# A change to a kernel

A Trainium2 kernel in raw Bass. Each change is traced through the code before it is run; then its result is given, and at the end why.

## The inputs

From the reference program:

~~~python
kernel_name = 'mk_dlrm_tower_d1_rec_r8_26dd7d'
~~~

The reference program's inputs, by name, type and shape:

~~~text
r_dense_features: float32 [512, 128]
ids: int32 [512, 26]
tbl_0: float32 [1250, 128]
tbl_1: float32 [1250, 128]
tbl_2: float32 [12500, 128]
tbl_3: float32 [1000, 128]
tbl_4: float32 [1000, 128]
tbl_5: float32 [1250, 128]
tbl_6: float32 [125000, 128]
tbl_7: float32 [1250, 128]
tbl_8: float32 [1000, 128]
tbl_9: float32 [1250, 128]
tbl_10: float32 [1000, 128]
tbl_11: float32 [1000, 128]
tbl_12: float32 [1250, 128]
tbl_13: float32 [12500, 128]
tbl_14: float32 [1000, 128]
tbl_15: float32 [1250, 128]
tbl_16: float32 [12500, 128]
tbl_17: float32 [1000, 128]
tbl_18: float32 [12500, 128]
tbl_19: float32 [1000, 128]
tbl_20: float32 [1000, 128]
tbl_21: float32 [12500, 128]
tbl_22: float32 [12500, 128]
tbl_23: float32 [12500, 128]
tbl_24: float32 [1000, 128]
tbl_25: float32 [1000, 128]
W_top1: float32 [607, 512]
b_top1: float32 [512]
W_top2: float32 [512, 256]
b_top2: float32 [256]
W_top3: float32 [256, 1]
~~~

## The kernel

This version passes the check below.

~~~python
from contextlib import ExitStack
import numpy as np
import concourse.bass as bass
from concourse import mybir
ALU = mybir.AluOpType
ACT = mybir.ActivationFunctionType
F32 = mybir.dt.float32
F32R = mybir.dt.float32r
BF16 = mybir.dt.bfloat16
I32 = mybir.dt.int32
P = 128
B = 512
D = 128
F = 26
N = F + 1
NPAD = 32
TILES = B // P
BANK = 512
H1, H2 = 512, 256
M1, M2 = H1 // P, H2 // P
ONEHOT_TABLES = [4, 10, 11, 19, 20, 24, 25, 3, 8, 14]
LOOKUP_FROM = [0] * 8 + [P, 2 * P]
V = 1000
CH = 8
CH_V = CH - 1
VP = V // CH
VP_A = VP // 16 * 16
NOH = len(ONEHOT_TABLES)
WHOLE = LOOKUP_FROM.count(0)
TABLE_RING = 4
WORK_RING = 2
ROWS_RING = 3
def is_gathered(f, t):
    return f not in ONEHOT_TABLES or t * P < LOOKUP_FROM[ONEHOT_TABLES.index(f)]
GATHERED = [f for f in range(F) if is_gathered(f, 0)]
SOURCES = [[f + 1 for f in GATHERED if is_gathered(f, t)] for t in range(TILES)]
GROUPS = [(t, s[i:i + 4]) for t, s in enumerate(SOURCES) for i in range(0, len(s), 4)]
GROUPS[-1:] = [(TILES - 1, GROUPS[-1][1][:-1]), (TILES - 1, GROUPS[-1][1][-1:])]
AFTER_LOOKUP = [[], [0], [1], [2], [3], [4], [5], [6, 7], [8], [9, 10]]
IN_MIDDLE = [[11], [14], [16]]
AT_END = [[12, 13], [15], [17, 18]]
ORDER = sum(AFTER_LOOKUP, [])
for _t in range(TILES - 1):
    ORDER += IN_MIDDLE[_t] + AT_END[_t]
assert ORDER == list(range(len(GROUPS)))
GROUPS_UP_TO = [sum(t <= tile for t, _ in GROUPS) for tile in range(TILES)]
WARM_UP = 14
HIGH, LOW = PARTS = range(2)
TRI = 3
TRIANGLE = []
_at = 0
for _i in range(0, N, TRI):
    TRIANGLE.append((_i, N - 1 - _i, _at))
    _at += TRI * (N - 1 - _i)
ZC = -(-_at // P)
ZUSED = _at
FIRST_COPIES = sum(at < P for _, _, at in TRIANGLE)
FIRST_ROWS = FIRST_COPIES * TRI
BY_VECTOR = len(TRIANGLE) - 2
def runs(features):
    out = []
    for slot, n in enumerate(features):
        if out and out[-1][1] + out[-1][2] == n:
            out[-1][2] += 1
        else:
            out.append([slot, n, 1])
    return out
def weight_rows():
    first_row = [D + sum(N - 1 - a for a in range(i)) for i in range(N)]
    out = []
    for i, length, at in TRIANGLE:
        for u in range(TRI):
            row, z, left = first_row[i + u], at + u * length, N - 1 - (i + u)
            if out and out[-1][0] + out[-1][2] == row and out[-1][1] + out[-1][2] == z:
                out[-1][2] += left
            elif left > 0:
                out.append([row, z, left])
    cut = []
    for row, z, left in out:
        while left:
            k = min(left, P - z % P)
            cut.append((row, z, k))
            row, z, left = row + k, z + k, left - k
    return cut
def build(nc, dense_by_column, ids, ids_by_table, tables, w1, b1, w2, b2, w3, identity, table_rows, out):
    with ExitStack() as ctx:
        def sb(name, shape, dt):
            return ctx.enter_context(nc.sbuf_tensor(name, shape, dt))
        def sem(name):
            return ctx.enter_context(nc.semaphore(name))
        ident_sb = sb("ident_sb", [P, P], F32)
        row_id = sb("row_id", [P, CH], F32)
        minus_row_id = sb("minus_row_id", [P, 1], F32)
        distance = sb("distance", [VP, B], F32)
        ident = ident_sb[:, :]
        zeros = sb("zeros", [P, BANK], BF16)
        ids_sb = sb("ids_sb", [P, TILES, F], I32)
        dense_sb = sb("dense_sb", [D, B], F32)
        rows_sb = sb("rows_sb", [P, ROWS_RING, len(GATHERED), D], F32)
        xt = sb("xt", [P, B, N], F32)
        table_sb = sb("table_sb", [VP, TABLE_RING, CH * D], F32)
        parts_sb = [sb(f"part{i}_sb", [VP, WORK_RING, CH * D], F32R) for i in PARTS]
        idrow = sb("idrow", [P, TABLE_RING, B], I32)
        onehot = sb("onehot", [VP, WORK_RING, CH, B], F32R)
        zz = sb("zz", [P, N + 1, NPAD], F32)
        z = sb("z", [P, ZC * P], F32)
        zt = sb("zt", [P, 2, ZC, P], F32)
        h1 = sb("h1", [P, 2, M1, P], F32)
        h2 = sb("h2", [P, TILES, M2, P], F32)
        w1z = sb("w1z", [P, ZC, H1], F32)
        w1d = sb("w1d", [P, 3, H1], F32)
        w2_sb = sb("w2_sb", [P, M1, H2], F32)
        w3_sb = sb("w3_sb", [P, M2], F32)
        b1_sb = sb("b1_sb", [P, M1], F32)
        b2_sb = sb("b2_sb", [P, M2], F32)
        y_sb = sb("y_sb", [P, P], F32)
        def bank(name, banks=1):
            return ctx.enter_context(nc.psum_tensor(name, [P, banks, BANK], F32))
        ps_a = bank("ps_a", 2)
        ps_rows = bank("ps_rows", 2)
        ps_gram = bank("ps_gram", 2)
        ps_z = bank("ps_z")
        ps_h2 = bank("ps_h2")
        SPB = NPAD // 2
        ids_landed = sem("ids_landed")
        ident_landed = sem("ident_landed")
        row_id_landed = sem("row_id_landed")
        dense_landed = sem("dense_landed")
        w1d_landed = sem("w1d_landed")
        w1z_landed = sem("w1z_landed")
        layers_landed = sem("layers_landed")
        idrow_landed = [sem(f"idrow_landed{i}") for i in range(TABLE_RING)]
        table_landed = [sem(f"table_landed{i}") for i in range(TABLE_RING)]
        group_landed = [sem(f"group_landed{g}") for g in range(len(GROUPS))]
        zeros_ready = sem("zeros_ready")
        w1z_zeroed = sem("w1z_zeroed")
        gram_zeroed = sem("gram_zeroed")
        w1d_summed = sem("w1d_summed")
        onehot_ready = sem("onehot_ready")
        last_onehot_ready = sem("last_onehot_ready")
        dense_copied = sem("dense_copied")
        row_id_negated = sem("row_id_negated")
        distance_ready = sem("distance_ready")
        part_ready = [sem(f"part{i}_ready") for i in PARTS]
        lookup_done = sem("lookup_done")
        lookup_copied = sem("lookup_copied")
        group_turned = sem("group_turned")
        group_copied = sem("group_copied")
        gram_done = sem("gram_done")
        blocks_turned = sem("blocks_turned")
        first_chunk_packed = sem("first_chunk_packed")
        triangle_packed = sem("triangle_packed")
        z_turned = sem("z_turned")
        z_copied = sem("z_copied")
        h1_done = sem("h1_done")
        h1_low_ready = sem("h1_low_ready")
        h1_high_ready = sem("h1_high_ready")
        h2_done = sem("h2_done")
        h2_ready = sem("h2_ready")
        y_done = sem("y_done")
        y_copied = sem("y_copied")
        stored = sem("stored")
        def diagonal(i, length):
            flat, step = zz[:, :, :].rearrange("p m n -> p (m n)"), NPAD + 1
            first = i * step + 1
            return flat[:, first:first + TRI * step].rearrange("p (r l) -> p r l", r=TRI)[:, :, 0:length]
        def z_bank(t, c):
            return ps_rows[:, 0, :] if t == TILES - 1 and c == 0 else ps_z[:, 0, :]
        def h2_block(t, m):
            return ps_rows[:, 1, 0:P] if t == TILES - 1 and m == M2 - 1 else ps_h2[:, 0, m * P:(m + 1) * P]
        def y_row(t):
            return ps_h2[NPAD * t:NPAD * t + 1, 0, H2:H2 + P]
        W1Z = weight_rows()
        block = ctx.enter_context(nc.Block())
        @block.sync
        def _(sp):
            def load_table(h):
                s, f = h % TABLE_RING, ONEHOT_TABLES[h]
                if h >= TABLE_RING:
                    sp.wait_ge(lookup_done, h - TABLE_RING + 1)
                sp.dma_start(idrow[:, s, :], ids_by_table[f:f + 1, :].to_broadcast([P, B])).then_inc(idrow_landed[s], 16)
                rows = tables[f].rearrange("(p c) d -> p (c d)", c=CH)
                sp.dma_start(table_sb[0:VP_A, s, :], rows[0:VP_A, :]).then_inc(table_landed[s], 16)
                sp.dma_start(table_sb[VP_A:VP, s, :], rows[VP_A:VP, :]).then_inc(table_landed[s], 16)
            sp.dma_start(ids_sb[:, :, :], ids.rearrange("(t p) f -> p t f", p=P)).then_inc(ids_landed, 16)
            sp.dma_start(row_id[:, :], table_rows).then_inc(row_id_landed, 16)
            load_table(0)
            sp.dma_start(ident_sb[:, :], identity).then_inc(ident_landed, 16)
            sp.dma_start(dense_sb[:, :], dense_by_column).then_inc(dense_landed, 16)
            for h in range(1, TABLE_RING):
                load_table(h)
            sp.wait_ge(w1z_zeroed, 1)
            per_table = -(-len(W1Z) // (NOH - TABLE_RING))
            for h in range(TABLE_RING, NOH):
                load_table(h)
                if h == TABLE_RING:
                    sp.dma_start(w1d[:, 0, :], w1[0:D, :]).then_inc(w1d_landed, 16)
                    sp.dma_start(w1d[:, 1, :], w1[w1.shape[0] - D:, :]).then_inc(w1d_landed, 16)
                first = (h - TABLE_RING) * per_table
                for row, at, count in W1Z[first:first + per_table]:
                    sp.dma_start(w1z[at % P:at % P + count, at // P, :], w1[row:row + count, :]).then_inc(w1z_landed, 16)
            sp.dma_start(w2_sb[:, :, :], w2.rearrange("(m p) n -> p m n", p=P)).then_inc(layers_landed, 16)
            with nc.allow_non_contiguous_dma(reason="biases and the last layer's weights: a value per partition"):
                sp.dma_start(w3_sb[:, :], w3.rearrange("(m p) o -> p (m o)", p=P)).then_inc(layers_landed, 16)
                sp.dma_start(b1_sb[:, :], b1.rearrange("(m p) -> p m", p=P)).then_inc(layers_landed, 16)
                sp.dma_start(b2_sb[:, :], b2.rearrange("(m p) -> p m", p=P)).then_inc(layers_landed, 16)
            sp.wait_ge(y_copied, TILES)
            sp.dma_start(out.rearrange("(t p) o -> t (o p)", p=P), y_sb[0:P:NPAD, :]).then_inc(stored, 16)
            sp.wait_ge(stored, 16)
        @block.gpsimd
        def _(pool):
            pool.wait_ge(ids_landed, 16)
            for g, (t, features) in enumerate(GROUPS):
                if t >= ROWS_RING and t != GROUPS[g - 1][0]:
                    pool.wait_ge(group_turned, GROUPS_UP_TO[t - ROWS_RING])
                for n in features:
                    f = n - 1
                    pool.indirect_dma_start(
                        rows_sb[:, t % ROWS_RING, GATHERED.index(f), :], None, tables[f],
                        bass.IndirectOffsetOnAxis(ids_sb[:, t, f:f + 1], 0),
                    ).then_inc(group_landed[g], 16)
        @block.tensor
        def _(pe):
            def lookup(h):
                w, lo = h % WORK_RING, LOOKUP_FROM[h]
                if h >= 2:
                    pe.wait_ge(lookup_copied, h - 1)
                for part in PARTS:
                    pe.wait_ge(part_ready[part], h + 1)
                    for c in range(CH):
                        if part == HIGH and c < CH_V:
                            pe.wait_ge(onehot_ready, CH_V * h + c + 1)
                        elif part == HIGH:
                            pe.wait_ge(last_onehot_ready, h + 1)
                        last = pe.matmul(ps_a[:, h % 2, lo:], parts_sb[part][:, w, c * D:(c + 1) * D],
                                         onehot[:, w, c, lo:], start=(part == HIGH and c == 0),
                                         stop=(part == LOW and c == CH - 1))
                last.then_inc(lookup_done, 1)
            def turn_group(g):
                t, features = GROUPS[g]
                if g >= 2:
                    pe.wait_ge(group_copied, g - 1)
                if g == 0:
                    pe.wait_ge(ident_landed, 16)
                pe.wait_ge(group_landed[g], 16 * len(features))
                for slot, n in enumerate(features):
                    last = pe.transpose(ps_rows[:, g % 2, slot * P:(slot + 1) * P],
                                        rows_sb[:, t % ROWS_RING, GATHERED.index(n - 1), :], ident)
                last.then_inc(group_turned, 1)
            def gram(t, half):
                if half == 0:
                    pe.wait_ge(group_copied, GROUPS_UP_TO[t])
                    pe.wait_ge(lookup_copied, sum(lo < (t + 1) * P for lo in LOOKUP_FROM))
                    if t == 0:
                        pe.wait_ge(dense_copied, 1)
                        pe.wait_ge(gram_zeroed, 1)
                    else:
                        pe.wait_ge(blocks_turned, t)
                for s in range(SPB):
                    for j in range(P // NPAD):
                        x = xt[:, t * P + j * NPAD + half * SPB + s, :]
                        last = pe.matmul(ps_gram[j * NPAD:j * NPAD + N, half, s * N:(s + 1) * N], x, x,
                                         start=True, stop=True)
                if half == 1:
                    last.then_inc(gram_done, 1)
            def turn_z(t, chunks):
                if t < TILES - 1:
                    pe.wait_ge(triangle_packed, t + 1)
                elif 0 in chunks:
                    pe.wait_ge(first_chunk_packed, 1)
                else:
                    pe.wait_ge(triangle_packed, t + 2)
                if t:
                    pe.wait_ge(z_copied, t)
                for c in chunks:
                    last = pe.transpose(z_bank(t, c)[:, c * P:(c + 1) * P], z[:, c * P:(c + 1) * P], ident)
                last.then_inc(z_turned, 1)
            def layer1_dense(t):
                if t == 0:
                    pe.wait_ge(w1d_summed, 1)
                    pe.wait_ge(lookup_copied, NOH)
                else:
                    pe.wait_ge(h1_low_ready, t)
                    pe.wait_ge(h1_high_ready, t)
                for m in range(M1):
                    pe.matmul(ps_a[:, m // 2, (m % 2) * P:(m % 2 + 1) * P], w1d[:, 2, m * P:(m + 1) * P],
                              dense_sb[:, t * P:(t + 1) * P], start=(m % 2 == 0), stop=False, skip_group_check=True)
            def layer1_pairs(t, k, chunks=range(ZC)):
                if k == 0:
                    if t == 0:
                        pe.wait_ge(w1z_landed, 16 * len(W1Z))
                    pe.wait_ge(z_copied, t + 1 + (t == TILES - 1 and ZC - 1 in chunks))
                for m in range(2 * k, 2 * k + 2):
                    for c in chunks:
                        last = pe.matmul(ps_a[:, k, (m % 2) * P:(m % 2 + 1) * P], w1z[:, c, m * P:(m + 1) * P],
                                         zt[:, t % 2, c, :], start=False, stop=(c == ZC - 1), skip_group_check=True)
                if ZC - 1 in chunks:
                    last.then_inc(h1_done, 1)
            def layer2(t, half):
                if half == 0:
                    pe.wait_ge(layers_landed, 64)
                    if t:
                        pe.wait_ge(h2_ready, M2 * t)
                pe.wait_ge(h1_high_ready if half else h1_low_ready, t + 1)
                for k in range(half * M1 // 2, (half + 1) * M1 // 2):
                    for m in range(M2):
                        last = pe.matmul(ps_h2[:, 0, m * P:(m + 1) * P], w2_sb[:, k, m * P:(m + 1) * P], h1[:, t % 2, k, :],
                                         start=(k == 0 and m == 0), stop=(k == M1 - 1), skip_group_check=True)
                if half:
                    last.then_inc(h2_done, 1)
            def layer2_last():
                t = TILES - 1
                pe.wait_ge(y_copied, t)
                for half, ready in enumerate((h1_low_ready, h1_high_ready)):
                    pe.wait_ge(ready, t + 1)
                    for m in range(M2):
                        for k in range(half * M1 // 2, (half + 1) * M1 // 2):
                            last = pe.matmul(h2_block(t, m), w2_sb[:, k, m * P:(m + 1) * P], h1[:, t % 2, k, :],
                                             start=(k == 0), stop=(k == M1 - 1))
                        if half:
                            last.then_inc(h2_done, 1)
            def layer3(tiles):
                for k in range(M2):
                    if tiles[-1] == TILES - 1:
                        pe.wait_ge(h2_ready, M2 * (TILES - 1) + k + 1)
                    elif k == 0:
                        pe.wait_ge(h2_ready, M2 * (tiles[-1] + 1))
                    for t in tiles:
                        last = pe.matmul(y_row(t), w3_sb[:, k:k + 1], h2[:, t, k, :],
                                         start=(k == 0), stop=(k == M2 - 1))
                last.then_inc(y_done, 1)
            pe.wait_ge(zeros_ready, 1)
            for _ in range(WARM_UP):
                pe.matmul(ps_z[:, 0, :], zeros[:, 0:P], zeros[:, :], start=True, stop=True)
            for h in range(WHOLE):
                lookup(h)
                for g in AFTER_LOOKUP[h]:
                    turn_group(g)
            for half in range(2):
                gram(0, half)
            for h in range(WHOLE, NOH):
                lookup(h)
                for g in AFTER_LOOKUP[h]:
                    turn_group(g)
            turn_z(0, range(ZC))
            layer1_dense(0)
            for t in range(TILES - 2):
                gram(t + 1, 0)
                layer1_pairs(t, 0)
                for g in IN_MIDDLE[t]:
                    turn_group(g)
                layer1_pairs(t, 1)
                gram(t + 1, 1)
                layer2(t, 0)
                layer2(t, 1)
                for g in AT_END[t]:
                    turn_group(g)
                turn_z(t + 1, range(ZC))
                layer1_dense(t + 1)
            t = TILES - 2
            layer1_pairs(t, 0)
            for g in IN_MIDDLE[t]:
                turn_group(g)
            layer1_pairs(t, 1)
            for g in AT_END[t][:-1]:
                turn_group(g)
            layer2(t, 0)
            turn_group(AT_END[t][-1])
            layer2(t, 1)
            t = TILES - 1
            for half in range(2):
                gram(t, half)
            layer1_dense(t)
            turn_z(t, range(1))
            layer3(range(TILES - 1))
            layer1_pairs(t, 0, range(1))
            turn_z(t, range(1, ZC))
            layer1_pairs(t, 1, range(1))
            layer1_pairs(t, 0, range(1, ZC))
            layer1_pairs(t, 1, range(1, ZC))
            layer2_last()
            layer3([t])
        @block.vector
        def _(dve):
            dve.memset(zeros[:, :], 0.0).then_inc(zeros_ready, 1)
            dve.memset(w1z[:, :, :], 0.0).then_inc(w1z_zeroed, 1)
            dve.memset(ps_gram[:, :, 0:SPB * N], 0.0).then_inc(gram_zeroed, 1)
            dve.wait_ge(row_id_landed, 16)
            def prepare_lookup(h):
                s, w = h % TABLE_RING, h % WORK_RING
                dve.wait_ge(idrow_landed[s], 16 * (h // TABLE_RING + 1))
                if h >= WORK_RING:
                    dve.wait_ge(lookup_done, h - WORK_RING + 1)
                for c in range(CH_V):
                    dve.tensor_scalar(onehot[:, w, c, LOOKUP_FROM[h]:], idrow[0:VP, s, LOOKUP_FROM[h]:],
                                      row_id[0:VP, c:c + 1], None, ALU.is_equal).then_inc(onehot_ready, 1)
                dve.wait_ge(part_ready[HIGH], h + 1)
                dve.tensor_tensor(parts_sb[LOW][:, w, :], table_sb[:, s, :], parts_sb[HIGH][:, w, :].bitcast(F32),
                                  ALU.subtract).then_inc(part_ready[LOW], 1)
            for h in range(NOH):
                prepare_lookup(h)
            dve.memset(z[:, ZUSED:], 0.0)
            dve.wait_ge(w1d_landed, 32)
            dve.tensor_tensor(w1d[:, 2, :], w1d[:, 0, :], w1d[:, 1, :], ALU.add).then_inc(w1d_summed, 1)
            for t in range(TILES):
                dve.wait_ge(gram_done, t + 1)
                if t:
                    dve.wait_ge(triangle_packed, t)
                blocks = ps_gram[:, :, 0:SPB * N].rearrange("p k (s m) -> p m k s", m=N)
                if t < TILES - 1:
                    dve.transpose(zz[:, 0:N, :], blocks).then_inc(blocks_turned, 1)
                    dve.wait_ge(blocks_turned, t + 1)
                else:
                    dve.transpose(zz[:, 0:FIRST_ROWS, :], blocks[:, 0:FIRST_ROWS]).then_inc(blocks_turned, 1)
                    dve.transpose(zz[:, FIRST_ROWS:N, :], blocks[:, FIRST_ROWS:N]).then_inc(blocks_turned, 1)
                    dve.wait_ge(blocks_turned, t + 2)
                if t:
                    dve.wait_ge(z_turned, t)
                for i, length, at in TRIANGLE if t < TILES - 1 else TRIANGLE[FIRST_COPIES:BY_VECTOR]:
                    last = dve.tensor_copy(
                        z[:, at:at + TRI * length].rearrange("p (r l) -> p r l", r=TRI),
                        diagonal(i, length))
                last.then_inc(triangle_packed, 1)
                dve.wait_ge(h1_done, 2 * (t + 1))
                if t == 0:
                    dve.wait_ge(layers_landed, 64)
                if t >= 2:
                    dve.wait_ge(h2_done, t - 1)
                for m in range(M1 // 2, M1):
                    last = dve.tensor_scalar(h1[:, t % 2, m, :], ps_a[:, 1, (m % 2) * P:(m % 2 + 1) * P],
                                             b1_sb[:, m:m + 1], 0.0, ALU.add, ALU.max)
                last.then_inc(h1_high_ready, 1)
        @block.scalar
        def _(act):
            def round_table(h):
                s, w = h % TABLE_RING, h % WORK_RING
                act.wait_ge(table_landed[s], 32 * (h // TABLE_RING + 1))
                if h >= WORK_RING:
                    act.wait_ge(lookup_done, h - WORK_RING + 1)
                act.copy(parts_sb[HIGH][:, w, :], table_sb[:, s, :]).then_inc(part_ready[HIGH], 1)
            def last_onehot(h):
                s, w, lo = h % TABLE_RING, h % WORK_RING, LOOKUP_FROM[h]
                act.wait_ge(idrow_landed[s], 16 * (h // TABLE_RING + 1))
                if h == 0:
                    act.wait_ge(row_id_negated, 1)
                else:
                    act.wait_ge(last_onehot_ready, h)
                act.activation(distance[:, lo:], idrow[0:VP, s, lo:], ACT.Abs, bias=minus_row_id[0:VP, :]) \
                   .then_inc(distance_ready, 1)
                if h >= WORK_RING:
                    act.wait_ge(lookup_done, h - WORK_RING + 1)
                act.wait_ge(distance_ready, h + 1)
                act.activation(onehot[:, w, CH - 1, lo:], distance[:, lo:], ACT.Relu, bias=1.0, scale=-1.0) \
                   .then_inc(last_onehot_ready, 1)
            def copy_lookup(h):
                act.wait_ge(lookup_done, h + 1)
                lo = LOOKUP_FROM[h]
                act.copy(xt[:, lo:, ONEHOT_TABLES[h] + 1], ps_a[:, h % 2, lo:]).then_inc(lookup_copied, 1)
            def copy_group(g):
                t, features = GROUPS[g]
                act.wait_ge(group_turned, g + 1)
                for slot, n, count in runs(features):
                    last = act.copy(
                        xt[:, t * P:(t + 1) * P, n:n + count],
                        ps_rows[:, g % 2, slot * P:(slot + count) * P].rearrange("p (n b) -> p b n", n=count))
                last.then_inc(group_copied, 1)
            def pack_triangle(copies, turned, packed):
                act.wait_ge(blocks_turned, turned)
                act.wait_ge(z_turned, TILES - 1)
                for i, length, at in copies:
                    last = act.copy(z[:, at:at + TRI * length].rearrange("p (r l) -> p r l", r=TRI),
                                    diagonal(i, length))
                last.then_inc(packed, 1)
            def copy_z(t, chunks=range(ZC)):
                first, count = chunks[0], len(chunks)
                act.wait_ge(z_turned, t + 1 + (first > 0))
                if t >= 2:
                    act.wait_ge(h1_done, 2 * (t - 1))
                act.copy(zt[:, t % 2, first:first + count, :],
                         z_bank(t, first)[:, first * P:(first + count) * P].rearrange("p (c b) -> p c b", c=count)) \
                   .then_inc(z_copied, 1)
            def relu1_low(t):
                act.wait_ge(h1_done, 2 * t + 1)
                if t == 0:
                    act.wait_ge(layers_landed, 64)
                if t >= 2:
                    act.wait_ge(h2_done, t - 1)
                for m in range(M1 // 2):
                    last = act.activation(h1[:, t % 2, m, :], ps_a[:, 0, m * P:(m + 1) * P], ACT.Relu, bias=b1_sb[:, m:m + 1])
                last.then_inc(h1_low_ready, 1)
            def relu2(t):
                for m in range(M2):
                    act.wait_ge(h2_done, t + 1 + (m if t == TILES - 1 else 0))
                    act.activation(h2[:, t, m, :], h2_block(t, m), ACT.Relu, bias=b2_sb[:, m:m + 1]) \
                       .then_inc(h2_ready, 1)
            def copy_y(t):
                act.wait_ge(y_done, 2 if t == TILES - 1 else 1)
                act.copy(y_sb[NPAD * t:NPAD * t + 1, :], y_row(t)).then_inc(y_copied, 1)
            act.wait_ge(row_id_landed, 16)
            act.mul(minus_row_id[:, :], row_id[:, CH - 1:CH], -1.0).then_inc(row_id_negated, 1)
            for h in range(WORK_RING):
                last_onehot(h)
                round_table(h)
            act.wait_ge(dense_landed, 16)
            act.copy(xt[:, :, 0], dense_sb[:, :]).then_inc(dense_copied, 1)
            for h in range(NOH):
                copy_lookup(h)
                if h + WORK_RING < NOH:
                    round_table(h + WORK_RING)
                    last_onehot(h + WORK_RING)
                for g in AFTER_LOOKUP[h]:
                    copy_group(g)
            copy_z(0)
            for t in range(TILES - 2):
                relu1_low(t)
                for g in IN_MIDDLE[t]:
                    copy_group(g)
                relu2(t)
                for g in AT_END[t]:
                    copy_group(g)
                copy_z(t + 1)
            t = TILES - 2
            relu1_low(t)
            for g in IN_MIDDLE[t] + AT_END[t]:
                copy_group(g)
            relu2(t)
            pack_triangle(TRIANGLE[:FIRST_COPIES], TILES, first_chunk_packed)
            copy_z(t + 1, range(1))
            pack_triangle(TRIANGLE[BY_VECTOR:], TILES + 1, triangle_packed)
            copy_z(t + 1, range(1, ZC))
            for t in range(TILES - 1):
                copy_y(t)
            t = TILES - 1
            relu1_low(t)
            relu2(t)
            copy_y(t)
_INPUTS = ["ids"] + [f"tbl_{f}" for f in range(F)] + ["W_top1", "b_top1", "W_top2", "b_top2", "W_top3"]
def kernel(**inputs):
    import concourse.bacc as bacc
    from concourse.bass_utils import run_bass_kernel_spmd
    nc = bacc.Bacc("TRN2", target_bir_lowering=False, num_devices=1)
    arrays = {name: np.ascontiguousarray(inputs[name]) for name in _INPUTS}
    arrays["dense_by_column"] = np.ascontiguousarray(np.asarray(inputs["r_dense_features"]).T)
    arrays["ids_by_table"] = np.ascontiguousarray(np.asarray(inputs["ids"]).T)
    arrays["identity"] = np.eye(P, dtype=np.float32)
    arrays["table_rows"] = np.arange(P * CH, dtype=np.float32).reshape(P, CH)
    a = {name: nc.dram_tensor(name, x.shape, mybir.dt.from_np(x.dtype), kind="ExternalInput").ap()
         for name, x in arrays.items()}
    out = nc.dram_tensor("y", (B, 1), F32, kind="ExternalOutput").ap()
    build(nc, a["dense_by_column"], a["ids"], a["ids_by_table"], [a[f"tbl_{f}"] for f in range(F)],
          a["W_top1"], a["b_top1"], a["W_top2"], a["b_top2"], a["W_top3"], a["identity"], a["table_rows"], out)
    result = run_bass_kernel_spmd(nc, [arrays], core_ids=[0])
    return result.results[0]["y"]
~~~

## The check

Each version is built for the chip and then run in the instruction-level simulator with its race detector on. The run must end, and the outputs must be finite and agree with the reference within bounds. A version can fail by a data race, a semaphore race, a deadlock, NaN or inf, wrong values, a read of memory that it has not written, or a refusal by the build. The simulator fills memory that was never written with NaN and refuses most reads of bytes that still belong to an earlier tile.

## Change 1, to the kernel above

~~~diff
--- before.py
+++ after.py
@@ -106,14 +106,15 @@
         z = sb("z", [P, ZC * P], F32)
         zt = sb("zt", [P, 2, ZC, P], F32)
         h1 = sb("h1", [P, 2, M1, P], F32)
-        h2 = sb("h2", [P, TILES, M2, P], F32)
+        relu2_w3 = sb("relu2_w3", [P, H2], F32)
         w1z = sb("w1z", [P, ZC, H1], F32)
         w1d = sb("w1d", [P, 3, H1], F32)
         w2_sb = sb("w2_sb", [P, M1, H2], F32)
-        w3_sb = sb("w3_sb", [P, M2], F32)
+        w3_sb = sb("w3_sb", [P, H2], F32)
         b1_sb = sb("b1_sb", [P, M1], F32)
-        b2_sb = sb("b2_sb", [P, M2], F32)
-        y_sb = sb("y_sb", [P, P], F32)
+        b2_sb = sb("b2_sb", [1, H2], F32)
+        ones = sb("ones", [1, P], F32)
+        y_sb = sb("y_sb", [P, TILES], F32)
         def bank(name, banks=1):
             return ctx.enter_context(nc.psum_tensor(name, [P, banks, BANK], F32))
         ps_a = bank("ps_a", 2)
@@ -156,9 +157,8 @@
         h1_low_ready = sem("h1_low_ready")
         h1_high_ready = sem("h1_high_ready")
         h2_done = sem("h2_done")
-        h2_ready = sem("h2_ready")
-        y_done = sem("y_done")
-        y_copied = sem("y_copied")
+        ones_ready = sem("ones_ready")
+        y_ready = sem("y_ready")
         stored = sem("stored")
         def diagonal(i, length):
             flat, step = zz[:, :, :].rearrange("p m n -> p (m n)"), NPAD + 1
@@ -166,10 +166,8 @@
             return flat[:, first:first + TRI * step].rearrange("p (r l) -> p r l", r=TRI)[:, :, 0:length]
         def z_bank(t, c):
             return ps_rows[:, 0, :] if t == TILES - 1 and c == 0 else ps_z[:, 0, :]
-        def h2_block(t, m):
-            return ps_rows[:, 1, 0:P] if t == TILES - 1 and m == M2 - 1 else ps_h2[:, 0, m * P:(m + 1) * P]
-        def y_row(t):
-            return ps_h2[NPAD * t:NPAD * t + 1, 0, H2:H2 + P]
+        def h2_rows(t):
+            return ps_h2[:, 0, 0:H2]
         W1Z = weight_rows()
         block = ctx.enter_context(nc.Block())
         @block.sync
@@ -201,12 +199,15 @@
                     sp.dma_start(w1z[at % P:at % P + count, at // P, :], w1[row:row + count, :]).then_inc(w1z_landed, 16)
             sp.dma_start(w2_sb[:, :, :], w2.rearrange("(m p) n -> p m n", p=P)).then_inc(layers_landed, 16)
             with nc.allow_non_contiguous_dma(reason="biases and the last layer's weights: a value per partition"):
-                sp.dma_start(w3_sb[:, :], w3.rearrange("(m p) o -> p (m o)", p=P)).then_inc(layers_landed, 16)
                 sp.dma_start(b1_sb[:, :], b1.rearrange("(m p) -> p m", p=P)).then_inc(layers_landed, 16)
-                sp.dma_start(b2_sb[:, :], b2.rearrange("(m p) -> p m", p=P)).then_inc(layers_landed, 16)
-            sp.wait_ge(y_copied, TILES)
-            sp.dma_start(out.rearrange("(t p) o -> t (o p)", p=P), y_sb[0:P:NPAD, :]).then_inc(stored, 16)
-            sp.wait_ge(stored, 16)
+            sp.dma_start(w3_sb[:, :], w3.rearrange("n o -> o n").to_broadcast([P, H2])).then_inc(layers_landed, 16)
+            sp.dma_start(b2_sb[:, :], b2.rearrange("(o n) -> o n", o=1)).then_inc(layers_landed, 16)
+            with nc.allow_non_contiguous_dma(reason="the result: a value per partition"):
+                for first, count in ((0, TILES - 1), (TILES - 1, 1)):
+                    sp.wait_ge(y_ready, first + count)
+                    sp.dma_start(out[first * P:(first + count) * P, :].rearrange("(t p) o -> p (t o)", p=P),
+                                 y_sb[:, first:first + count]).then_inc(stored, 16)
+            sp.wait_ge(stored, 32)
         @block.gpsimd
         def _(pool):
             pool.wait_ge(ids_landed, 16)
@@ -296,39 +297,19 @@
                                          zt[:, t % 2, c, :], start=False, stop=(c == ZC - 1), skip_group_check=True)
                 if ZC - 1 in chunks:
                     last.then_inc(h1_done, 1)
+            def layer2_bias(t):
+                if t == 0:
+                    pe.wait_ge(layers_landed, 64)
+                    pe.wait_ge(ones_ready, 1)
+                if t:
+                    pe.wait_ge(y_ready, t)
+                pe.matmul(h2_rows(t), ones[:, :], b2_sb[:, :], start=True, stop=False)
             def layer2(t, half):
-                if half == 0:
-                    pe.wait_ge(layers_landed, 64)
-                    if t:
-                        pe.wait_ge(h2_ready, M2 * t)
                 pe.wait_ge(h1_high_ready if half else h1_low_ready, t + 1)
                 for k in range(half * M1 // 2, (half + 1) * M1 // 2):
-                    for m in range(M2):
-                        last = pe.matmul(ps_h2[:, 0, m * P:(m + 1) * P], w2_sb[:, k, m * P:(m + 1) * P], h1[:, t % 2, k, :],
-                                         start=(k == 0 and m == 0), stop=(k == M1 - 1), skip_group_check=True)
+                    last = pe.matmul(h2_rows(t), h1[:, t % 2, k, :], w2_sb[:, k, :], start=False, stop=(k == M1 - 1))
                 if half:
                     last.then_inc(h2_done, 1)
-            def layer2_last():
-                t = TILES - 1
-                pe.wait_ge(y_copied, t)
-                for half, ready in enumerate((h1_low_ready, h1_high_ready)):
-                    pe.wait_ge(ready, t + 1)
-                    for m in range(M2):
-                        for k in range(half * M1 // 2, (half + 1) * M1 // 2):
-                            last = pe.matmul(h2_block(t, m), w2_sb[:, k, m * P:(m + 1) * P], h1[:, t % 2, k, :],
-                                             start=(k == 0), stop=(k == M1 - 1))
-                        if half:
-                            last.then_inc(h2_done, 1)
-            def layer3(tiles):
-                for k in range(M2):
-                    if tiles[-1] == TILES - 1:
-                        pe.wait_ge(h2_ready, M2 * (TILES - 1) + k + 1)
-                    elif k == 0:
-                        pe.wait_ge(h2_ready, M2 * (tiles[-1] + 1))
-                    for t in tiles:
-                        last = pe.matmul(y_row(t), w3_sb[:, k:k + 1], h2[:, t, k, :],
-                                         start=(k == 0), stop=(k == M2 - 1))
-                last.then_inc(y_done, 1)
             pe.wait_ge(zeros_ready, 1)
             for _ in range(WARM_UP):
                 pe.matmul(ps_z[:, 0, :], zeros[:, 0:P], zeros[:, :], start=True, stop=True)
@@ -351,6 +332,7 @@
                     turn_group(g)
                 layer1_pairs(t, 1)
                 gram(t + 1, 1)
+                layer2_bias(t)
                 layer2(t, 0)
                 layer2(t, 1)
                 for g in AT_END[t]:
@@ -364,6 +346,7 @@
             layer1_pairs(t, 1)
             for g in AT_END[t][:-1]:
                 turn_group(g)
+            layer2_bias(t)
             layer2(t, 0)
             turn_group(AT_END[t][-1])
             layer2(t, 1)
@@ -372,17 +355,18 @@
                 gram(t, half)
             layer1_dense(t)
             turn_z(t, range(1))
-            layer3(range(TILES - 1))
+            layer2_bias(t)
             layer1_pairs(t, 0, range(1))
             turn_z(t, range(1, ZC))
             layer1_pairs(t, 1, range(1))
             layer1_pairs(t, 0, range(1, ZC))
             layer1_pairs(t, 1, range(1, ZC))
-            layer2_last()
-            layer3([t])
+            for half in range(2):
+                layer2(t, half)
         @block.vector
         def _(dve):
             dve.memset(zeros[:, :], 0.0).then_inc(zeros_ready, 1)
+            dve.memset(ones[:, :], 1.0).then_inc(ones_ready, 1)
             dve.memset(w1z[:, :, :], 0.0).then_inc(w1z_zeroed, 1)
             dve.memset(ps_gram[:, :, 0:SPB * N], 0.0).then_inc(gram_zeroed, 1)
             dve.wait_ge(row_id_landed, 16)
@@ -402,6 +386,12 @@
             dve.memset(z[:, ZUSED:], 0.0)
             dve.wait_ge(w1d_landed, 32)
             dve.tensor_tensor(w1d[:, 2, :], w1d[:, 0, :], w1d[:, 1, :], ALU.add).then_inc(w1d_summed, 1)
+            def layer3(t):
+                dve.wait_ge(h2_done, t + 1)
+                if t:
+                    dve.wait_ge(y_ready, t)
+                dve.scalar_tensor_tensor(relu2_w3[:, :], h2_rows(t), 0.0, w3_sb[:, :], ALU.max, ALU.mult,
+                                         accum_out=y_sb[:, t:t + 1]).then_inc(y_ready, 1)
             for t in range(TILES):
                 dve.wait_ge(gram_done, t + 1)
                 if t:
@@ -421,6 +411,8 @@
                         z[:, at:at + TRI * length].rearrange("p (r l) -> p r l", r=TRI),
                         diagonal(i, length))
                 last.then_inc(triangle_packed, 1)
+                if 0 < t < TILES - 1:
+                    layer3(t - 1)
                 dve.wait_ge(h1_done, 2 * (t + 1))
                 if t == 0:
                     dve.wait_ge(layers_landed, 64)
@@ -430,6 +422,8 @@
                     last = dve.tensor_scalar(h1[:, t % 2, m, :], ps_a[:, 1, (m % 2) * P:(m % 2 + 1) * P],
                                              b1_sb[:, m:m + 1], 0.0, ALU.add, ALU.max)
                 last.then_inc(h1_high_ready, 1)
+                if t >= TILES - 2:
+                    layer3(t)
         @block.scalar
         def _(act):
             def round_table(h):
@@ -488,14 +482,6 @@
                 for m in range(M1 // 2):
                     last = act.activation(h1[:, t % 2, m, :], ps_a[:, 0, m * P:(m + 1) * P], ACT.Relu, bias=b1_sb[:, m:m + 1])
                 last.then_inc(h1_low_ready, 1)
-            def relu2(t):
-                for m in range(M2):
-                    act.wait_ge(h2_done, t + 1 + (m if t == TILES - 1 else 0))
-                    act.activation(h2[:, t, m, :], h2_block(t, m), ACT.Relu, bias=b2_sb[:, m:m + 1]) \
-                       .then_inc(h2_ready, 1)
-            def copy_y(t):
-                act.wait_ge(y_done, 2 if t == TILES - 1 else 1)
-                act.copy(y_sb[NPAD * t:NPAD * t + 1, :], y_row(t)).then_inc(y_copied, 1)
             act.wait_ge(row_id_landed, 16)
             act.mul(minus_row_id[:, :], row_id[:, CH - 1:CH], -1.0).then_inc(row_id_negated, 1)
             for h in range(WORK_RING):
@@ -515,7 +501,6 @@
                 relu1_low(t)
                 for g in IN_MIDDLE[t]:
                     copy_group(g)
-                relu2(t)
                 for g in AT_END[t]:
                     copy_group(g)
                 copy_z(t + 1)
@@ -523,17 +508,13 @@
             relu1_low(t)
             for g in IN_MIDDLE[t] + AT_END[t]:
                 copy_group(g)
-            relu2(t)
             pack_triangle(TRIANGLE[:FIRST_COPIES], TILES, first_chunk_packed)
             copy_z(t + 1, range(1))
             pack_triangle(TRIANGLE[BY_VECTOR:], TILES + 1, triangle_packed)
             copy_z(t + 1, range(1, ZC))
             for t in range(TILES - 1):
-                copy_y(t)
-            t = TILES - 1
+                t = TILES - 1
             relu1_low(t)
-            relu2(t)
-            copy_y(t)
 _INPUTS = ["ids"] + [f"tbl_{f}" for f in range(F)] + ["W_top1", "b_top1", "W_top2", "b_top2", "W_top3"]
 def kernel(**inputs):
     import concourse.bacc as bacc
~~~

### Trace

1. Hunks in order.
   - SBUF: `h2` goes. `relu2_w3 [P, H2]` and `ones [1, P]` come. `w3_sb` becomes `[P, H2]`, `b2_sb` `[1, H2]`, `y_sb` `[P, TILES]`.
   - Semaphores: `h2_ready`, `y_done`, `y_copied` go. `ones_ready`, `y_ready` come.
   - `h2_block`, `y_row` become `h2_rows(t) = ps_h2[:, 0, 0:256]`.
   - SP: new loads of `w3_sb` and `b2_sb`; two stores waiting on `y_ready`, then `stored >= 32`.
   - PE: `layer2_bias` is new, `layer2` swaps its operands, `layer2_last` and `layer3` go.
   - DVE: memset of `ones`; `layer3(t)` is a `scalar_tensor_tensor` with `accum_out`.
   - ACT: `relu2` and `copy_y` go; an odd loop `for t in range(TILES - 1): t = TILES - 1` stays.

2. Space per partition: minus 4096 for `h2`, plus 1024 for `relu2_w3`, plus 1016 each for `w3_sb` and `b2_sb`, plus 512 for `ones`, minus 496 for `y_sb`. The net is minus 1024 bytes. PSUM is still 2+2+2+1+1 = 8 banks.

3. Loads. `layers_landed` gets 16 from each of w2, b1, w3, b2, which makes 64. The waits are still 64. `w3` is (256, 1); `w3.rearrange("n o -> o n")` is [1, 256] with step 1 along n, repeated over 128 partitions. A source may repeat. `b2` as [1, 256] is contiguous too. Neither needs the non-contiguous permission that it now stands outside.

4. Matmul shapes. A matmul gives `lhsT.T @ rhs`. In `layer2`, `h1[:, t % 2, k, :]` is [128 hidden, 128 batch] and `w2_sb[:, k, :]` is [128 hidden, 256], so the output is [128 batch, 256]. Four values of k cover 512 rows. The bias is `ones` [1, 128] with `b2_sb` [1, 256]: each batch row gets b2. All are fp32, and 256 columns take 1 KiB of one bank.

5. Is the accumulation group sound? `layer2_bias` has `start=True`, clearing the bits of bank `ps_h2` in all four quadrants and writing all 256 columns. The next writers of that bank are the four `start=False` matmuls on the same region, with `stop` at k = 3. By the Trainium skill's PSUM page these accumulate where the bit is set. Could another group clear the bits meanwhile? At t = 2, `turn_group(18)` goes to `ps_rows`. At t = 3, `layer1_pairs` goes to `ps_a` and `turn_z` to `ps_z`. No other line now targets `ps_h2`, so bias and products add up.

6. Who writes the bias operands before the first read? `dve.memset(ones[:, :], 1.0).then_inc(ones_ready, 1)` is met by `pe.wait_ge(ones_ready, 1)` at t = 0. `b2_sb` and `w2_sb` are met by `pe.wait_ge(layers_landed, 64)` there. Later tiles follow on the same queue. DVE first reads `w3_sb` in `layer3(0)`, in loop trip t = 1, after its own `layers_landed` wait in trip 0. Closed.

7. Operands of `layer3`: `h2_rows(t)` in PSUM, `w3_sb` in SBUF, one tensor each, so the limit of one PSUM tensor input holds. Both start at partition 0. The output is fp32 in SBUF. The formula is max(h2, 0) times w3, row by row; what is needed is the sum over 256 columns. The printed lines do not show the builder's definition of `accum_out`; read as the usual sum, column t of `y_sb` is the answer for 128 rows. The Trainium skill does not say which operation this particular accumulator uses, so some doubt remains.

8. DVE order: trip 0 calls no `layer3`; trip 1 calls `layer3(0)`; trip 2 calls `layer3(1)` and, after h1, `layer3(2)`; trip 3 calls `layer3(3)`. Each tile occurs once and in order. `relu2_w3` is overwritten each time, and the DRAIN is no visibility fence. `dve.wait_ge(y_ready, t)` waits for the completion of every earlier `layer3`, which orders those writes.

9. Is `ps_h2` protected between PE and DVE? PE writes it in tile t only after `pe.wait_ge(y_ready, t)`, hence after DVE read tile t-1. DVE reads after `h2_done >= t + 1`, which the k = 3 matmul raises itself. Only one engine is in the bank at a time. Closed.

10. Can these waits form a cycle? Trace the values.
   - Tile 0: the bias waits for loads only. `layer2(0, ·)` needs h1 low and high 1, from ACT and DVE after `h1_done` 1 and 2. `h2_done` = 1.
   - DVE trip 1 needs `gram_done` 2; `gram(1, 1)` was issued before the bias of tile 0. It packs, so `turn_z(1)` can run. `layer3(0)` then sees `h2_done` 1, and `y_ready` = 1.
   - PE bias 1 needs `y_ready` 1, which DVE gives before its wait on `h1_done` 4. `h2_done` = 2.
   - DVE trip 2: `gram_done` 3, pack, `layer3(1)`, `y_ready` = 2, then `h1_done` 6.
   - PE bias 2 needs 2 and comes after both `layer1_pairs(2, ·)`. `layer2(2, 1)` needs h1 high 3, which DVE writes before `layer3(2)`. `h2_done` = 3, then `y_ready` = 3.
   - PE then runs `gram(3, ·)`, which does not wait for `layer3(2)`; DVE takes trip 3 afterwards.
   - PE bias 3 needs `y_ready` 3, given by DVE before trip 3. `layer2(3, ·)` needs h1 counts of 4, after `h1_done` 7 and 8. `h2_done` = 4, `y_ready` = 4.
   No cycle.

11. Removed ACT waits: what did `relu2` order besides its own data? The reuse of `h1[:, t % 2]` is held by `h2_done >= t - 1` in both `relu1_low` and the DVE loop: at t = 2 the value 1, at t = 3 the value 2. `h2_done` rises once per tile, so the counts fit. The reuse of `zt` is held by `h1_done >= 2 * (t - 1)`. `pack_triangle` has `blocks_turned` and `z_turned`. `copy_group` has `group_turned`, and PE holds back with `group_copied`.

12. `ps_rows` at the tail: `turn_z(3, range(1))` writes bank 0, last used by group 18. `gram(3, 0)` has already waited for all 19 `group_copied`. The old second-block use of bank 1 is gone. `ps_z` is guarded by `z_copied >= 3`.

13. The odd ACT loop only rebinds t to 3; `relu1_low(3)` follows. It is harmless.

14. Stores. The first waits for `y_ready >= 3` and sends columns 0:3 to rows 0:384; the second waits for 4 and sends column 3 to rows 384:512. `"(t p) o -> p (t o)"` maps out[t*128+p] to y_sb[p, t], and the grouping with o = 1 gives steps 1 and 128. DVE's write of column 3 may overlap the first DMA, but the bytes differ. `stored` reaches 32 only when both have landed. DVE alone raises `y_ready`, so no other increment can satisfy a wait.

15. Weighing: no fault was met. The riskiest new access is the reuse of `ps_h2` by `layer2_bias`, closed by `pe.wait_ge(y_ready, t)`. The remaining uncertainty is the meaning of `accum_out`. The forecast is a pass.

Verdict before the run: it passes the check (chance of passing: 88 in 100).

### Result

The version passed the check. It also gave the right result on a Trainium2 chip.

## Why change 1 passed

A near version failed with a data race:

~~~text
PsumBankConflict: PSUM bank conflict (core 0): PE WRITE(ps_h2) and the earlier DVE READ(ps_h2) both use PSUM bank 7, partitions 0-31, and nothing orders them: the earlier instruction is DVE instruction #109 and engine PE is only synchronized with DVE instructions through #108.
[cut]
~~~

From that version to this one:

~~~diff
--- before.py
+++ after.py
@@ -168,5 +168,5 @@
             return ps_rows[:, 0, :] if t == TILES - 1 and c == 0 else ps_z[:, 0, :]
         def h2_rows(t):
-            return ps_h2[:, 0, t % 2 * H2:(t % 2 + 1) * H2]
+            return ps_h2[:, 0, 0:H2]
         W1Z = weight_rows()
         block = ctx.enter_context(nc.Block())
@@ -302,6 +302,6 @@
                     pe.wait_ge(layers_landed, 64)
                     pe.wait_ge(ones_ready, 1)
-                if t >= 2:
-                    pe.wait_ge(y_ready, t - 1)
+                if t:
+                    pe.wait_ge(y_ready, t)
                 pe.matmul(h2_rows(t), ones[:, :], b2_sb[:, :], start=True, stop=False)
             def layer2(t, half):
~~~

The place most likely to break is bank `ps_h2`. PE refills it with `layer2_bias` for tile t while DVE may still be reading tile t-1 in `layer3`. The lines that keep it right are `if t:` / `pe.wait_ge(y_ready, t)`. Only `layer3` raises `y_ready`, once per tile and in order, so PE starts tile t only after DVE has finished reading tile t-1. DVE in turn waits for `h2_done >= t + 1`.

The near version split the bank into halves, `t % 2 * H2:(t % 2 + 1) * H2`, and waited only for `y_ready >= t - 1` from t = 2. The addresses of neighbouring tiles were disjoint, but both halves lie in one 2 KiB bank. Its message says that a PE write and DVE read #109 use bank 7, partitions 0-31, with PE synchronized only through #108. The read is likely a `layer3` of the preceding tile; the message does not name the line.

The deciding rule comes from the message and from the Trainium skill's PSUM page: two engines are kept apart by bank and quadrant, not by address. No chip run of the near version is shown (not run).

The trace in hindsight. The forecast was right. Step 9 decided it: `ps_h2` is reused only after `y_ready` reaches t. Step 10 says of tile 0 "The bias waits for loads only"; it also waits for `ones_ready` 1, raised by a DVE memset early in its stream, so no cycle follows. The recounted figures stand: minus 1024 bytes per partition, 64 on `layers_landed`, 19 groups, `h1_done` 7 and 8 for the last tile. Step 7 rested on a guess that `accum_out` sums over the columns; the correct values settle that for this call. The runs also settle step 3's view that the two moved loads build outside the non-contiguous permission.

To carry over. When a PSUM result moves from one engine's consumer to another's, check that the producer waits for the previous reader of the whole bank; disjoint columns in that bank do not replace the wait.
